# A change to a kernel

A Trainium2 kernel in raw Bass. Each change is traced through the code before it is run; then its result is given, and at the end why.

## The inputs

The reference program's inputs, by name, type and shape:

~~~text
L0_attn_x: float32 [2, 2048, 256]
L0_attn_w_qkv: float32 [768, 256]
L0_attn_b_qkv: float32 [768]
L0_attn_w_o: float32 [256, 256]
L0_attn_b_o: float32 [256]
L0_ffn_W_Q: float32 [256, 256]
L0_ffn_W_K: float32 [256, 256]
L0_ffn_W_O: float32 [256, 256]
L0_ffn_W_inv: float32 [256, 256]
L0_ffn_V_fwd: float32 [8, 256, 64]
L0_ffn_W_fwd: float32 [8, 256, 64]
L0_ffn_U_fwd: float32 [8, 256, 64]
L0_ffn_b_fwd: float32 [8, 256]
L0_ffn_V_inv: float32 [8, 256, 64]
L0_ffn_W_inv_exp: float32 [8, 256, 64]
L0_ffn_U_inv: float32 [8, 256, 64]
L0_ffn_b_inv: float32 [8, 256]
L0_ffn_router_w1: float32 [256, 256]
L0_ffn_router_b1: float32 [256]
L0_ffn_router_w2: float32 [8, 256]
L0_ffn_router_b2: float32 [8]
L0_ffn_alpha_bi: float32 []
L0_ffn_expert_bias: float32 [8]
L1_attn_w_qkv: float32 [256, 768]
L1_attn_b_qkv: float32 [768]
L1_attn_w_out: float32 [256, 256]
L1_attn_b_out: float32 [256]
L1_ffn_weight: float32 [256, 256]
L1_ffn_gate_w: float32 [8, 256]
L1_ffn_lora_U: float32 [8, 16, 256]
L1_ffn_lora_V: float32 [8, 256, 16]
~~~

## The kernel

This version passes the check below. Parts that the changes do not touch are left out, as marked.

~~~python
from contextlib import ExitStack
import concourse.bass as bass
from concourse import mybir
F32 = mybir.dt.float32
F32R = mybir.dt.float32r
BF16 = mybir.dt.bfloat16
I32 = mybir.dt.int32
ALU = mybir.AluOpType
ACT = mybir.ActivationFunctionType
AX = mybir.AxisListType
P = 128
B, T, D, H = 2, 2048, 256, 16
C = D // H
DK = D // P
CH = 512
NCH = T // CH
TT = CH // P
KT = T // P
# ... lines 19 to 21 left out
G = 4
NG = B * H // G
# ... lines 24 to 26 left out
WIN = P + 2 * REACH
# ... lines 28 to 36 left out
def split_matmul(nc, out, stationary, moving, n_k, start, stop):
    last = None
    passes = [(k, s, m) for k in range(n_k) for s, m in ((0, 0), (0, 1), (1, 0))]
    for n, (k, s, m) in enumerate(passes):
        last = nc.tensor.matmul(out, stationary(s, k), moving(m, k), start=start and n == 0,
                                stop=stop and n == len(passes) - 1, skip_group_check=True)
    return last
class Names:
# ... lines 45 to 54 left out
    def ps(self, name, cols):
        return self.ctx.enter_context(self.nc.psum_tensor(f"{self.tag}_{name}", [P, cols], F32))
    def sem(self, name):
        sem = self.nc.alloc_semaphore(name=f"{self.tag}_{name}")
        self.sems.append(sem)
        return sem
def phase_weights(nc, W, I, L):
    with ExitStack() as ctx:
# ... lines 63 to 70 left out
        pos = n.sb("pos", [P, KT], I32)
        posf = n.sb("posf", [P, KT])
        lb = n.sb("lb", [64, 2])
        bank = n.ps("bank", 8 * CH)
# ... lines 75 to 98 left out
        rows = [(W["bqk"][:, l, :], I["b_qkv"][l][0:2 * D].rearrange("(m p) -> p m", p=P)) for l in (0, 1)]
        rows += [(W["bv"][:, l, :], I["b_qkv"][l][2 * D:3 * D].unsqueeze(0).broadcast_to([P, D])) for l in (0, 1)]
        rows += [(W["bo"][:, l, :], I["b_o"][l].unsqueeze(0).broadcast_to([P, D])) for l in (0, 1)]
        rows += [(W["b1"][:], I["router_b1"].rearrange("(m p) -> p m", p=P))]
        rows += [(W["alpha"][:], I["alpha"].unsqueeze(0).broadcast_to([P, 1]))]
        rows += [(lb[32 * r:32 * r + E, j:j + 1], I[k].rearrange("(p o) -> p o", o=1))
                 for r in (0, 1) for j, k in enumerate(("router_b2", "expert_bias"))]
# ... lines 106 to 124 left out
        def _(act):
            def plain_high_part(i):
                g, dst, src, factor = plain[i]
                act.wait_ge(loaded[g], DMA * len(loads[g]))
                nc.scalar.activation(dst(0), src, ACT.Copy, scale=factor).then_inc(plain_high, 1)
            with nc.allow_non_contiguous_dma("biases, a few hundred bytes"):
                for dst, src in rows:
                    act.dma_start(dst, src).then_inc(rows_loaded, DMA)
            for m, dst in ((0, WIQ), (1, WIK)):
                act.wait_ge(product, m + 1)
                nc.scalar.activation(dst[:].rearrange("p k n -> p (k n)"), bank[:, m * CH:(m + 1) * CH],
                                     ACT.Copy).then_inc(high, 1)
            for j in range(N_SPLIT):
                act.wait_ge(product, 3 + j)
                dst = split_target(W, j)
                nc.scalar.activation(dst(0), bank[:, (2 + j % 6) * CH:(3 + j % 6) * CH],
                                     ACT.Copy).then_inc(high, 1)
# ... lines 142 to 145 left out
            for r in range(3):
                rows_of = slice(32 * r, 32 * r + 2 * E)
                last = nc.scalar.activation(W["bO"][rows_of, :], bank[rows_of, 0:D], ACT.Copy)
            last.then_inc(high, 1)
        @block.tensor
        def _(pe):
# ... lines 152 to 154 left out
            for m, src in ((0, WQ), (1, WK)):
                for t in range(DK):
                    for k in range(DK):
                        last = nc.tensor.matmul(bank[:, m * CH + t * D:m * CH + (t + 1) * D],
                                                square["WinvT"][:, k, t * P:(t + 1) * P], src[:, k, :],
                                                start=(k == 0), stop=(k == DK - 1), skip_group_check=True)
# ... lines 161 to 164 left out
            for t in range(DK):
                for r, left in enumerate((WQ, WIQ)):
                    for k in range(DK):
                        o = (2 + j % 6) * CH + r * D
                        last = nc.tensor.matmul(bank[:, o:o + D], left[:, k, t * P:(t + 1) * P],
                                                square["W1T"][:, k, :], start=(k == 0),
                                                stop=(k == DK - 1), skip_group_check=True)
                last.then_inc(product, 1)
                j += 1
            for left, right in ((WQ, "Vf"), (WIQ, "Vi"), (WK, "Wf"), (WIK, "Wi")):
                have(right)
                for t in range(DK):
                    if j >= 6:
                        pe.wait_ge(low, j - 5)
                    for k in range(DK):
                        last = nc.tensor.matmul(bank[:, (2 + j % 6) * CH:(3 + j % 6) * CH],
# ... lines 181 to 185 left out
            for half in range(4):
                u = wide["Uf" if half < 2 else "Ui"]
                pe.wait_ge(low, j - 5)
                for r in range(2):
                    m = 2 * (half % 2) + r
                    for k in range(DK):
                        o = (2 + j % 6) * CH + r * D
                        last = nc.tensor.matmul(bank[:, o:o + D], u[:, k, m * P:(m + 1) * P],
                                                square["WOT"][:, k, :], start=(k == 0),
                                                stop=(k == DK - 1), skip_group_check=True)
                last.then_inc(product, 1)
                j += 1
            for r in range(3):
                for k in range(DK):
                    last = nc.tensor.matmul(bank[32 * r:32 * r + 2 * E, 0:D], bT[:, k, :], square["WOT"][:, k, :],
                                            start=(k == 0), stop=(k == DK - 1), skip_group_check=True)
            last.then_inc(product, 1)
        @block.vector
        def _(dve):
# ... lines 205 to 210 left out
            for j in range(N_SPLIT):
                dve.wait_ge(high, 3 + j)
                dst = split_target(W, j)
                nc.vector.tensor_tensor(dst(1), bank[:, (2 + j % 6) * CH:(3 + j % 6) * CH], f32(dst(0)),
# ... lines 215 to 222 left out
            nc.vector.tensor_tensor(W["bO"][32:32 + 2 * E, :], bank[32:32 + 2 * E, 0:D],
# ... lines 224 to 226 left out
            dve.wait_ge(rows_loaded, DMA * len(rows))
# ... lines 228 to 233 left out
        def _(pool):
# ... lines 235 to 239 left out
            pool.iota(pos[:], [[P, KT]], base=1, channel_multiplier=1).then_inc(drawn, 1)
# ... lines 241 to 279 left out
        last = nc.vector.bn_aggr(L["mean_var"][:, u, t], L["stats"][:, u, t])
# ... lines 281 to 294 left out
def phase_project(nc, W, S, L, x_dram, layer, KQ=None):
    first = layer == 0
    NQ, NV = (2, 1) if first else (4, 2)
    with ExitStack() as ctx:
# ... lines 299 to 369 left out
        def store_parts(sp, i, u):
            c = 2 * i + u
            tok = ds(i * CH, CH)
            for m in range(4):
                wait_apart(sp, rest_ready, NQ + 4 * c + m + 1, passed)
                sp.dma_start(S["halves"][m // 2, u, :, (m % 2) * P:(m % 2 + 1) * P, tok]
# ... lines 376 to 392 left out
        def _(sp):
# ... lines 394 to 415 left out
            with sp.Fori(0, NCH - 1) as i:
# ... lines 417 to 426 left out
        def _(pool):
            with pool.Fori(0, NCH - 1) as i:
# ... lines 429 to 431 left out
        def _(dve):
# ... lines 433 to 503 left out
            with dve.Fori(0, NCH - 1) as i:
# ... lines 505 to 507 left out
        def _(act):
            def turned(i, u):
                c = 2 * i + u
                act.wait_ge(stored[u], chunk_stores * (i + 1))
                for k in range(DK):
                    act.wait_ge(t_ready, c + 1)
                    nc.scalar.activation(xT[:, u, 0, k, :], ps_t[:, k * CH:(k + 1) * CH], ACT.Copy
                                         ).then_inc(t_high, 1)
                if first:
                    for k in range(DK):
                        act.wait_ge(cum_done, cum_seed + DK * c + k + 1)
                        nc.scalar.activation(cT[:, u, 0, k, :], cum[:, k, :], ACT.Copy).then_inc(c_high, 1)
# ... lines 520 to 542 left out
            if first:
                nc.scalar.activation(logT[:], W["ones"][0:64, 0:1].broadcast_to([64, CH]), ACT.Copy).then_inc(logT_clear, 1)
# ... lines 545 to 557 left out
            with act.Fori(0, NCH - 1) as i:
# ... lines 559 to 561 left out
        def _(pe):
# ... lines 563 to 598 left out
            def router_logits(i, u):
# ... lines 600 to 602 left out
                for m in range(DK):
                    for r in range(2):
                        last = nc.tensor.matmul(ps_l[32 * r:32 * r + E, :], W["w2"][:, m, :], gelu[:, r, m, :],
                                                start=(m == 0), stop=(m == DK - 1), skip_group_check=True)
# ... lines 607 to 627 left out
            with pe.Fori(0, NCH - 1) as i:
# ... lines 629 to 631 left out
NIT = NG * NCH
HALF_ROWS = 3 * C
ROW_M0 = HALF_ROWS
SIDE = 64
HALVES_ROWS = [(0, 0, 0), (C, 0, 1), (2 * C, 1, 0)]
PAIR = 2
def load_halves(sp, K, Q, S, kq_loaded, g, par):
    b, f0 = g // NG2, (g % NG2) * G * C
    for side in range(2):
        for row, k_part, q_part in HALVES_ROWS:
            r0 = side * SIDE + row
            def rows_of(which, part, t0, n):
                return S["halves"][which, ds(b, 1), part, ds(f0, G * C), t0:t0 + n].rearrange(
                    "o (s z c) t -> z c (o s) t", s=PAIR, z=2)[side]
            sp.dma_start(f32(K[r0:r0 + C, ds(par * (PAIR * T), PAIR * T)]).rearrange("c (s t) -> c s t", s=PAIR),
                         rows_of(1, k_part, 0, T)).then_inc(kq_loaded, DMA)
            for qc in range(NCH):
                dst = Q[r0:r0 + C, ds(par * (PAIR * T) + qc * PAIR * CH, PAIR * CH)]
                sp.dma_start(f32(dst).rearrange("c (s t) -> c s t", s=PAIR), rows_of(0, q_part, qc * CH, CH)
                             ).then_inc(kq_loaded, DMA)
HALVES_LOADS = 2 * len(HALVES_ROWS) * (1 + NCH)
def halves_rows(S, which, part, side, slots, t0, n):
    f0 = slots.start * 2 * C
    return S["halves"][which, 0:1, part, f0:f0 + (slots.stop - slots.start) * 2 * C, t0:t0 + n].rearrange(
        "o (s z c) t -> z c (o s) t", z=2, c=C)[side]
def load_first_keys(sp, K, S, slot, done):
    for side in range(2):
        for row, k_part, q_part in HALVES_ROWS:
            r0 = side * SIDE + row
            sp.dma_start(f32(K[r0:r0 + C, slot * T:(slot + 1) * T]).rearrange("c (s t) -> c s t", s=1),
                         halves_rows(S, 1, k_part, side, slice(slot, slot + 1), 0, T)).then_inc(done, DMA)
def load_first_queries(eng, Q, S, qc, done):
    for side in range(2):
        for row, k_part, q_part in HALVES_ROWS:
            r0 = side * SIDE + row
            eng.dma_start(f32(Q[r0:r0 + C, qc * PAIR * CH:(qc + 1) * PAIR * CH]).rearrange("c (s t) -> c s t", s=PAIR),
                          halves_rows(S, 0, q_part, side, slice(0, PAIR), qc * CH, CH)).then_inc(done, DMA)
FIRST_LOADS = 2 * len(HALVES_ROWS)
HALF_FT = KR // P
def load_turned(sp, S, xT, cT, done, b, t0):
    for part in range(2):
        for k in range(DK):
            for tile, key in ((xT, "xT"), (cT, "cT")):
                sp.dma_start(f32(tile[:, part, k, :]), S[key][b, part, k, :, t0:t0 + CH]).then_inc(done, DMA)
def load_weights(sp, S, wb, done, half, b, t0):
    src = S["w"].rearrange("(f z) b t -> z f b t", z=2)
    for z in range(2):
        each = src[z, half * HALF_FT:(half + 1) * HALF_FT, b, t0:t0 + CH]
        sp.dma_start(wb[z * R:(z + 1) * R],
                     each.unsqueeze(0).broadcast_to([R, HALF_FT, CH])).then_inc(done, DMA)
# ... lines 682 to 688 stand in the diff
    TURN = NU - EARLY + 2
# ... lines 690 to 702 stand in the diff
        return p * ROUND / NPOS + UNIT_LAG if p < NPOS else 2 * ROUND
    def values_due(v):
        return (v + 1) * ROUND / KT + LAG if v < KT - LATE else 2 * ROUND
    def unit_at(p):
        s = EARLY + (p if p < TURN else p - 1)
        return 1 + s // NU, s % NU
    with ExitStack() as ctx:
        n = Names(nc, ctx, "a0")
        K = n.sb("K", [P, 2 * LONG], F32R)
        Q = n.sb("Q", [P, 2 * LONG], F32R)
        V = n.sb("V", [P, KT, G * VC])
        prob = n.sb("prob", [P, RINGP, CH])
        maxes = n.sb("maxes", [P, 2, PAIR, TT, NCH])
        neg_max = n.sb("neg_max", [P, G * TT])
        m_parts = n.sb("m_parts", [G * TT, 2, P], F32R)
        oT = n.sb("oT", [P, CH])
        recip = n.sb("recip", [P, TT, G])
        o_out = n.sb("o_out", [P, TT, G, C])
        WAT = 4
        w_turns = [(b, i) for b in range(B) for i in range(NCH)]
        r_top, r_total, r_inv = (prob[:, t, 0:B * KT * 2] for t in range(3))
        ps_a = n.ps("ps_a", 4 * CH)
        ps_s = n.ps("ps_s", 3 * CH)
        ps_o = n.ps("ps_o", CH)
        passed = n.sem("passed")
        rows_set = n.sem("rows_set")
        kq_loaded = n.sem("kq_loaded")
        k_first = [n.sem(f"k_first{slot}") for slot in range(PAIR)]
        q_first = n.sem("q_first")
        router_step = n.sem("router_step")
        router_exp = n.sem("router_exp")
        w_turned = n.sem("w_turned")
        w_copied = n.sem("w_copied")
        w_stored = n.sem("w_stored")
# ... lines 737 to 745 left out
        exp_done = n.sem("exp_done")
        pv_done = n.sem("pv_done")
        oT_ready = n.sem("oT_ready")
        o_turned = n.sem("o_turned")
# ... lines 750 to 760 left out
        def _(sp):
            for slot in range(PAIR):
                load_first_keys(sp, K, S, slot, k_first[slot])
            for qc in range(1, NCH):
                load_first_queries(sp, Q, S, qc, kq_loaded)
# ... lines 766 to 769 left out
            load_halves(sp, K, Q, S, kq_loaded, 1, 1)
            def values(g):
                for q in range(4):
                    wait_apart(sp, pv_done, KT * (NCH * g) + 4 * (q + 1), passed)
                    load_v(sp, g, q)
            with sp.Fori(1, NG - 1) as g:
                values(g)
                wait_apart(sp, kq_loaded, HALVES_LOADS * DMA * (g + 1), passed)
                load_halves(sp, K, Q, S, kq_loaded, g + 1, (g + 1) % 2)
# ... lines 779 to 783 left out
        def _(pool):
            def store_maxima(c):
                pool.wait_ge(m_low, c + 1)
                for side in range(2):
                    for part in range(2):
                        row = side * SIDE + ROW_M0 + part
                        dst = Q[row:row + 1, ds((c % (2 * NCH)) * (PAIR * CH), PAIR * CH)]
# ... lines 791 to 801 left out
            with pool.Fori(0, NIT - 1) as it:
                store_maxima(it + 1)
                store_output(it)
            store_output(NIT - 1)
            store_output(NIT)
            pool.wait_ge(o_stored, DMA * (NIT + 2))
        @block.vector
        def _(dve):
            def bank_of(it, p):
                return ((1 + it + p) % 2) * 2 * CH
            def split_maxima(c, o):
                dve.wait_ge(mT_ready, c + 1)
                if not isinstance(c, int) or c > 0:
                    dve.wait_ge(m_loaded, 4 * DMA * c)
                turned = ps_a[0:G * TT, o:o + P]
                nc.vector.tensor_copy(m_parts[:, 0, :], turned).then_inc(m_high, 1)
                dve.wait_ge(m_high, c + 1)
                nc.vector.tensor_tensor(m_parts[:, 1, :], turned, f32(m_parts[:, 0, :]), ALU.subtract
                                        ).then_inc(m_low, 1)
            def maximum(c, k, o):
                slot, qt, kc = k // (TT * NCH), (k // NCH) % TT, k % NCH
                if k == 0 and (not isinstance(c, int) or c > 0):
                    dve.wait_ge(nm_ready, c)
                dve.wait_ge(a_ready, NU * c + k + 1)
                nc.vector.tensor_reduce(maxes[:, :, slot, qt, kc],
                                        ps_a[:, o:o + 2 * CH].rearrange("p (z k) -> p z k", z=2), AX.X, ALU.max
                                        ).then_inc(a_done, 1)
            def whole_maxima(c):
                dve.wait_ge(a_done, 2 + NU * (c + 1))
                if not isinstance(c, int) or c > 0:
                    dve.wait_ge(mT_ready, c)
                nc.vector.tensor_reduce(neg_max[:], maxes[:].rearrange("p z s q k -> p (z s q) k"),
                                        AX.X, ALU.max, negate=True).then_inc(nm_ready, 1)
            def normalise(it, o):
                dve.wait_ge(o_turned, it + 1)
                turned = ps_a[:, o + CH:o + 2 * CH].rearrange("p (a h w) -> p a h w", a=TT, h=G)
                nc.vector.reciprocal(recip[:], turned[:, :, :, C]).then_inc(o_recip, 1)
                dve.wait_ge(o_recip, it + 1)
                dve.wait_ge(o_stored, DMA * (it + 1))
                nc.vector.tensor_tensor(o_out[:], turned[:, :, :, 0:C],
                                        recip[:].unsqueeze(3).broadcast_to([P, TT, G, C]), ALU.mult
                                        ).then_inc(o_done, 1)
            def iteration(it, parity, more):
                for p in range(NPOS):
                    if p == TURN:
                        split_maxima(it + 1, bank_of(parity, p))
                        normalise(it, bank_of(parity, p))
                        continue
                    step, k = unit_at(p)
                    if step == 1 or more:
                        maximum(it + step, k, bank_of(parity, p))
                    if k == NU - 1:
                        whole_maxima(it + 1)
            nc.vector.memset(ps_o[:], 0.0).then_inc(o_clear, 1)
            dve.sem_inc(a_done, 2)
            dve.sem_inc(o_done, 1)
            router_weights_vector(nc, dve, W, r_top, r_total, r_inv, router_step, router_exp)
            dve.wait_ge(router_step, 7)
            for k in range(NU):
                maximum(0, k, bank_of(0, k))
            whole_maxima(0)
            for p in range(TURN - 2, NPOS):
                if p == TURN:
                    split_maxima(0, bank_of(1, p))
                else:
                    maximum(1, unit_at(p)[1], bank_of(1, p))
            with dve.Fori(0, NIT // 2 - 1) as i:
                iteration(2 * i, 0, True)
                iteration(2 * i + 1, 1, True)
            iteration(NIT - 2, 0, False)
            normalise(NIT - 1, bank_of(0, 1))
            normalise(NIT, bank_of(0, 0))
# ... lines 874 to 891 stand in the diff
                nc.scalar.activation(oT[:], ps_o[:], ACT.Copy).then_inc(oT_ready, 1)
            load_first_queries(act, Q, S, 0, q_first)
            for side in range(2):
                for row in range(2):
                    r = side * SIDE + ROW_M0 + row
                    act.dma_start(f32(K[r:r + 1, :]), W["ones"][:, 0:2 * LONG // P]).then_inc(rows_set, DMA)
            act.sem_inc(exp_done, 2)
            router_weights_scalar(nc, act, W, router_step, router_exp)
            nc.scalar.activation(oT[:], W["ones"][:, 0:1].broadcast_to([P, CH]), ACT.Copy).then_inc(oT_ready, 1)
            for w in range(len(w_turns)):
                act.wait_ge(w_turned, w + 1)
                nc.scalar.activation(prob[0:2 * E, WAT + w, :], ps_o[0:2 * E, :], ACT.Copy).then_inc(w_copied, 1)
            act.wait_ge(w_copied, len(w_turns))
            act.dma_start(S["w"].rearrange("e b t -> e (b t)"),
                          prob[0:2 * E, WAT:WAT + len(w_turns), :].rearrange("p w t -> p (w t)")).then_inc(w_stored, DMA)
            act.wait_ge(w_stored, DMA)
            for j in range(NJ):
                exponential(0, 0, j)
            with act.Fori(0, NIT // 2 - 1) as i:
                for r in (1, 2):
                    for j in range(NJ):
                        exponential(2 * i + r, r % 2, j)
                        if j == COPY_AT:
                            copy_output(2 * i + r - 1)
            for j in range(NJ):
                exponential(NIT - 1, 1, j)
                if j == COPY_AT:
                    copy_output(NIT - 2)
            copy_output(NIT - 1)
        @block.tensor
        def _(pe):
            def bank_of(r, p):
                return ((1 + r + p) % 2) * 2 * CH
            def bank_free(it, p):
                passed_by = p - 1 - (1 if TURN <= p - 2 else 0)
                pe.wait_ge(a_done, 2 + NU * (it + 1) + EARLY + passed_by)
            def maximum_scores(c, r, k, o):
                slot, qt, kc = k // (TT * NCH), (k // NCH) % TT, k % NCH
                half, qc = ((r // NCH) % 2) * LONG, r % NCH
                for side in range(2):
                    rows = slice(side * SIDE, side * SIDE + HALF_ROWS)
                    q0 = half + (qc * PAIR + slot) * CH + qt * P
                    k0 = half + slot * T + kc * CH
                    last = nc.tensor.matmul(ps_a[:, o + side * CH:o + (side + 1) * CH], Q[rows, q0:q0 + P],
                                            K[rows, k0:k0 + CH], start=True, stop=True)
                last.then_inc(a_ready, 1)
            def turn_maxima(c, o):
                pe.wait_ge(nm_ready, c + 1)
                nc.tensor.transpose(ps_a[0:G * TT, o:o + P], neg_max[:], W["ident"][:]).then_inc(mT_ready, 1)
            def turn_output(it, o):
                pe.wait_ge(oT_ready, it + 1)
                for a in range(TT):
                    last = nc.tensor.transpose(ps_a[:, o + CH + a * P:o + CH + (a + 1) * P],
                                               oT[:, a * P:(a + 1) * P], W["ident"][:])
# ... lines 946 to 961 stand in the diff
                    pe.wait_ge(v_loaded[kt // 4], DMA * ((it - r) // NCH + r // NCH + 1))
                if kt == 0:
                    pe.wait_ge(oT_ready, it + 1)
                pe.wait_ge(exp_done, 2 + NJ * it + group_of(G * kt + G - 1) + 1)
                for h in range(G):
                    ring = (STEP * (r % 2) + G * kt + h) % RINGP
                    last = nc.tensor.matmul(ps_o[h * VW:h * VW + VC, :], V[:, kt, h * VC:(h + 1) * VC],
                                            prob[:, ring, :], start=(kt == 0), stop=(kt == KT - 1),
                                            skip_group_check=True)
                last.then_inc(pv_done, 1)
            def iteration(it, r, more, turn, before):
                def unit(p):
                    o = bank_of(r, p)
                    if p == TURN:
                        if more:
                            bank_free(it, p)
                        elif turn:
                            pe.wait_ge(a_done, 2 + NU * NIT)
                        if turn:
                            turn_maxima(it + 1, o)
                            turn_output(it, o)
                        else:
                            pe.wait_ge(o_done, it + 1)
                            turn_output(it, bank_of(0, 1))
                        return
                    step, k = unit_at(p)
                    if (step == 1 and turn) or (step == 2 and more):
                        if k == 0 and (r + 2) % NCH == 0:
                            pe.wait_ge(kq_loaded, HALVES_LOADS * DMA * ((it - r) // NCH + (r + 2) // NCH + 1))
                        bank_free(it, p)
                        if p == TURN + 2:
                            pe.wait_ge(m_low, it + 2)
                            pe.wait_ge(o_done, it + 2)
                        maximum_scores(it + step, r + step, k, o)
                pe.wait_ge(m_loaded, 4 * DMA * (it + 1))
                p, v = 0, -LATE
                for j in range(NJ):
                    scores(it, r, j)
                    until = clock_of(j + 1) if j + 1 < NJ else 2 * ROUND
                    while min(unit_due(p), values_due(v)) < until:
                        if unit_due(p) <= values_due(v):
                            unit(p)
                            p += 1
                            continue
                        if v >= 0:
                            add_values(it, r, v)
                        elif before:
                            add_values(it - 1, r - 1 if r else 2 * NCH - 1, KT + v)
                        v += 1
                assert p == NPOS and v == KT - LATE
            def turn_weights(w):
# ... lines 1013 to 1017 left out
                for t in range(TT):
                    last = nc.tensor.transpose(ps_o[0:2 * E, t * P:(t + 1) * P],
# ... lines 1020 to 1023 left out
            pe.sem_inc(pv_done, KT)
# ... lines 1025 to 1042 left out
            for r in range(2 * NCH):
                iteration(r, r, True, True, r > 0)
            for it in range(2 * NCH, NIT - 2 * NCH):
                iteration(it, it % (2 * NCH), True, True, True)
            for r in range(2 * NCH):
                it = NIT - 2 * NCH + r
                iteration(it, r, it < NIT - 2, it < NIT - 1, True)
            for v in range(KT - LATE, KT):
                add_values(NIT - 1, 2 * NCH - 1, v)
            pe.wait_ge(o_done, NIT + 1)
            turn_output(NIT, bank_of(0, 0))
BAND_BUFS = 3
BAND_LONG = PAIR * T
HALF_T = T // 2
# ... lines 1057 to 1059 left out
def band_buffers(n, rows):
    KQ = {"K": n.sb("K", [P, BAND_BUFS * BAND_LONG], F32R), "Q": n.sb("Q", [P, BAND_BUFS * BAND_LONG], F32R),
# ... lines 1062 to 1066 left out
    KQ["xT"] = [KQ["K"][:, o:o + each].rearrange("p (a k t) -> p a k t", a=2, k=DK) for o in at]
    KQ["x"] = [rows[:, 0], rows[:, 1]]
    return KQ
def load_pairs(eng, S, which, side, g, slot, t0, t1, dst, done):
    f0 = (g % NG2) * G * C + (2 * slot + side) * C
    if which:
        src = S["halves"][1, g // NG2, 0, f0:f0 + C, t0:t1].unsqueeze(1).broadcast_to([C, 2, t1 - t0])
    else:
        src = S["halves"][0, g // NG2, :, f0:f0 + C, t0:t1].rearrange("a c t -> c a t")
    eng.dma_start(dst, src).then_inc(done, DMA)
def load_singles(eng, S, which, side, g, t0, t1, dst, done):
    b, f0 = g // NG2, (g % NG2) * G * C
    src = S["halves"][which, b:b + 1, which, f0:f0 + G * C, t0:t1].rearrange(
        "o (s z c) t -> z c (o s) t", s=PAIR, z=2)[side]
    eng.dma_start(dst, src).then_inc(done, DMA)
def load_keys(eng, S, KQ, side, g, t0, t1, slot, done):
    K, base, r0 = KQ["K"], (g % BAND_BUFS) * BAND_LONG, side * SIDE
    if slot < PAIR:
        dst = f32(K[r0:r0 + 2 * C, base + slot * T + t0:base + slot * T + t1])
        load_pairs(eng, S, 1, side, g, slot, t0, t1, dst, done)
    else:
        dst = f32(K[r0 + 2 * C:r0 + 3 * C, base:base + BAND_LONG]).rearrange("c (s t) -> c s t", s=PAIR)
        load_singles(eng, S, 1, side, g, t0, t1, dst[:, :, t0:t1], done)
def load_queries(eng, S, KQ, side, g, half, slot, done):
    Q, r0, t0 = KQ["Q"], side * SIDE, half * HALF_T
    if slot < PAIR:
        q0 = query(g, slot, t0)
        load_pairs(eng, S, 0, side, g, slot, t0, t0 + HALF_T, f32(Q[r0:r0 + 2 * C, q0:q0 + HALF_T]), done)
    else:
        q0 = query(g, 0, t0)
        dst = f32(Q[r0 + 2 * C:r0 + 3 * C, q0:q0 + PAIR * HALF_T]).rearrange("c (s t) -> c s t", s=PAIR)
# ... lines 1098 to 1123 left out
def phase_attend_band(nc, W, S, KQ, x_dram):
    scale = 1.0 / C ** 0.5
    LONG, BUFS = BAND_LONG, BAND_BUFS
    STEPS = NG * KT
    UNITS = NG * KT * PAIR
    HALF_QT = KT // 2
    HALF_UNITS = HALF_QT * PAIR
    AHEAD = 32
    LAG = 3
    BANKS = 3
    RING = 6
# ... lines 1135 to 1142 left out
    def unit_of(a):
        g, rest = a // (KT * PAIR), a % (KT * PAIR)
# ... lines 1145 to 1156 left out
    def pieces(s):
        lo, hi, first, _ = window(s % KT)
        out = []
        for c in range(lo // CH, (hi - 1) // CH + 1):
            q0, q1 = max(lo, c * CH), min(hi, (c + 1) * CH)
            touches = [t for t in range(KT) if window(t)[0] < (c + 1) * CH and window(t)[1] > c * CH]
            out.append((NCH * (s // KT) + c, q0 - c * CH, q1 - c * CH, first + q0 - lo,
                        s % KT == touches[0], s % KT == touches[-1]))
# ... lines 1165 to 1167 left out
    with ExitStack() as ctx:
        n = Names(nc, ctx, "a1")
        K, Q, kq_early, kq_loaded = (KQ[name] for name in ("K", "Q", "early", "loaded"))
        V = n.sb("V", [P, 2, KT, G * VC])
        prob = n.sb("prob", [P, RING, 2, PAIR, WIN])
# ... lines 1173 to 1176 left out
        oT = n.sb("oT", [P, 2, CH])
        recip = n.sb("recip", [P, 2, TT, G])
        o_out = n.sb("o_out", [P, 2, TT, G, C])
        ps_s = n.ps("ps_s", BANKS * CH)
        ps_a = n.ps("ps_a", BANKS * CH)
        ps_o = n.ps("ps_o", 2 * CH)
# ... lines 1183 to 1193 left out
        exp_done = n.sem("exp_done")
        mask_done = n.sem("mask_done")
        pv_done = n.sem("pv_done")
        oT_ready = n.sem("oT_ready")
        o_turned = n.sem("o_turned")
# ... lines 1199 to 1208 left out
        def _(sp):
            def store_maxima(h):
                q0 = query(h // 2, 0, (h % 2) * HALF_T)
                wait_apart(sp, m_low, h + 1, passed)
                for side in range(2):
                    for part in range(2):
                        row, k = side * SIDE + ROW_M0 + part, side * HALF_UNITS
                        sp.dma_start(f32(Q[row:row + 1, q0:q0 + PAIR * HALF_T]),
# ... lines 1217 to 1221 left out
            def prefetch(g, k):
                wait_apart(sp, s_ready, 2 * (KT * g + 2 * k + 2), passed)
# ... lines 1224 to 1235 left out
            for g in range(NG):
# ... lines 1237 to 1249 left out
                if 0 < g < NG - 1:
                    wait_apart(sp, pv_done, KT * g, passed)
# ... lines 1252 to 1257 left out
        def _(pool):
            def mask(s):
                lo, hi, first, last = window(s % KT)
                pool.wait_ge(exp_done, 2 * (s + 1))
                left = prob[:, s % RING, :, :, first:P].rearrange("p z s q -> p (z s) q")
                pool.affine_select(out=left, in_=left, compare_op=ALU.is_ge, fill=0.0, base=first,
                                   pattern=[[0, G], [1, P - first]], channel_multiplier=-1).then_inc(mask_done, 1)
                right = prob[:, s % RING, :, :, P:last].rearrange("p z s q -> p (z s) q")
# ... lines 1266 to 1270 left out
        def _(dve):
            def maximum(a):
                g, qt0, slot, side = unit_of(a)
                h, bank = half_of(a), (position["unit", a] % BANKS) * CH
# ... lines 1275 to 1277 left out
                for x in range(2):
                    _, _, first, last = window(qt0 + x)
                    k = side * HALF_UNITS + slot * HALF_QT + (qt0 + x) % HALF_QT
                    o = bank + x * WIN
# ... lines 1282 to 1299 left out
            def normalise(cc):
                dve.wait_ge(o_turned, cc + 1)
                turned = ps_o[:, (cc % 2) * CH:(cc % 2 + 1) * CH].rearrange("p (a h w) -> p a h w", a=TT, h=G)
# ... lines 1303 to 1316 left out
            nc.vector.memset(ps_o[:], 0.0).then_inc(o_clear, 1)
            for a in range(AHEAD):
                unit(a)
            for s in range(STEPS + LAG + 2):
                for a in (2 * s + AHEAD, 2 * s + AHEAD + 1):
                    unit(a)
                if s % 2 == 1 and LAG + 1 < s:
                    for earlier in (s - LAG - 2, s - LAG - 1):
# ... lines 1325 to 1327 left out
        def _(act):
            def exponential(s, side):
                _, _, first, last = window(s % KT)
                act.wait_ge(s_ready, 2 * s + side + 1)
                if s >= RING:
                    act.wait_ge(pv_done, s - RING + 1)
                bank = ((2 * s + side) % BANKS) * CH
                scores = ps_s[:, bank:bank + CH].rearrange("p (r q) -> p r q", r=PAIR)
                nc.scalar.activation(prob[:, s % RING, side, :, first:last], scores[:, :, first:last], ACT.Exp,
                                     scale=scale).then_inc(exp_done, 1)
            def copy_output(cc, s):
                act.wait_ge(pv_done, s + 1)
                if cc > 1:
                    act.wait_ge(o_turned, cc - 1)
                nc.scalar.activation(oT[:, cc % 2], ps_o[:, (cc % 2) * CH:(cc % 2 + 1) * CH], ACT.Copy
                                     ).then_inc(oT_ready, 1)
            for side in range(2):
                for row in range(2):
                    r = side * SIDE + ROW_M0 + row
                    act.dma_start(f32(K[r:r + 1, :]), W["ones"][:, 0:BUFS * LONG // P]).then_inc(rows_set, DMA)
            for k in range(PARTS):
                load_next(act, S, KQ, 1, 1, k)
            for s in range(STEPS + LAG + 1):
                if s < STEPS:
                    exponential(s, 0)
                    exponential(s, 1)
                    g, k = s // KT, s % KT // 2
                    if s % 2 == 1 and k < PARTS and g + 2 < NG:
                        load_next(act, S, KQ, 1, g + 2, k)
                if s % 2 == 0 and LAG < s:
                    for earlier in (s - LAG - 1, s - LAG):
                        for cc in ends_at(earlier):
                            copy_output(cc, earlier)
        @block.tensor
        def _(pe):
# ... lines 1363 to 1369 left out
            def maximum_scores(a):
                g, qt0, slot, side = unit_of(a)
                p = position["unit", a]
                if a % (KT * PAIR) == 0:
# ... lines 1374 to 1381 left out
                rows = slice(side * SIDE, side * SIDE + HALF_ROWS)
                for x in range(2):
                    lo, hi, first, last = window(qt0 + x)
                    o = (p % BANKS) * CH + x * WIN
                    last_mm = nc.tensor.matmul(ps_a[:, o + first:o + last],
                                               Q[rows, query(g, slot, (qt0 + x) * P):][:, 0:P],
                                               K[rows, base + lo:base + hi], start=True, stop=True,
                                               skip_group_check=True)
# ... lines 1390 to 1401 left out
            def scores(s, side):
                g, kt, u = s // KT, s % KT, 2 * s + side
# ... lines 1404 to 1409 left out
                if u >= BANKS:
                    pe.wait_ge(exp_done, u - BANKS + 1)
                rows = slice(side * SIDE, side * SIDE + ROW_M0 + 2)
                for slot in range(PAIR):
                    o = (u % BANKS) * CH + slot * WIN
                    k0 = base + slot * T + kt * P
                    for q0, q1 in ((lo, min(hi, HALF_T)), (max(lo, HALF_T), hi)):
                        if q0 < q1:
                            c0 = o + first + q0 - lo
                            last_mm = nc.tensor.matmul(ps_s[:, c0:c0 + q1 - q0], K[rows, k0:k0 + P],
                                                       Q[rows, query(g, slot, q0):][:, 0:q1 - q0],
                                                       start=True, stop=True, skip_group_check=True)
                last_mm.then_inc(s_ready, 1)
            def add_values(s):
                g, kt = s // KT, s % KT
# ... lines 1425 to 1427 left out
                for cc, q0, q1, c0, begins, ends in pieces(s):
# ... lines 1429 to 1431 left out
                    for h in range(G):
                        last_mm = nc.tensor.matmul(ps_o[h * VW:h * VW + VC, o + q0:o + q1],
                                                   V[:, g % 2, kt, h * VC:(h + 1) * VC],
                                                   prob[:, s % RING, h % 2, h // 2, c0:c0 + q1 - q0],
                                                   start=begins, stop=ends, skip_group_check=True)
                last_mm.then_inc(pv_done, 1)
            def turn_output(cc):
                o = (cc % 2) * CH
                pe.wait_ge(oT_ready, cc + 1)
                for a in range(TT):
                    last_mm = nc.tensor.transpose(ps_o[:, o + a * P:o + (a + 1) * P],
                                                  oT[:, cc % 2, a * P:(a + 1) * P], W["ident"][:])
                last_mm.then_inc(o_turned, 1)
# ... lines 1445 to 1448 left out
            for s in range(STEPS + LAG + 2):
# ... lines 1450 to 1453 left out
                if s % 2 == 0 and LAG < s < STEPS + LAG:
                    for earlier in (s - LAG - 1, s - LAG):
                        add_values(earlier)
                if s % 2 == 1 and LAG + 1 < s:
                    for earlier in (s - LAG - 2, s - LAG - 1):
# ... lines 1459 to 1463 left out
def router_weights_scalar(nc, act, W, step, exp_done):
    act.wait_ge(step, 2)
    nc.scalar.activation(W["logits"][:].rearrange("p b t r e -> p (b t r e)"),
                         W["logits"][:].rearrange("p b t r e -> p (b t r e)"), ACT.Exp
                         ).then_inc(exp_done, 1)
def router_weights_vector(nc, dve, W, top, total, inv, step, exp_done):
    groups = B * KT * 2
# ... lines 1471 to 1475 left out
    dve.wait_ge(exp_done, 1)
# ... lines 1477 to 1481 left out
    nc.vector.tensor_tensor(per_token, per_token,
                            W["inv_n"][:].unsqueeze(1).unsqueeze(3).broadcast_to([P, B, KT, 2]),
# ... lines 1484 to 1489 left out
def phase_combine_experts(nc, W, S, X, L, x_dram, out_dram):
# ... lines 1491 to 1498 left out
    with ExitStack() as ctx:
        n_ = Names(nc, ctx, "c0")
# ... lines 1501 to 1517 left out
        ps_s = n_.ps("ps_s", 2 * CH)
# ... lines 1519 to 1540 left out
        exp_done = n_.sem("exp_done")
# ... lines 1542 to 1547 left out
        def s_region(t):
            o = (t % 2) * CH + (t // 2) * D
            return ps_s[:, o:o + D]
# ... lines 1551 to 1553 left out
        def _(sp):
# ... lines 1555 to 1562 left out
            def rows(x, c):
                return x[batch(c), tokens(c), :].rearrange("(t p) d -> p t d", p=P)
            def load_normed(c):
                sp.dma_start(xn[:], rows(S["xn"], c)).then_inc(xn_loaded, DMA)
            def load_residual(c):
                sp.dma_start(x_io[:, c % 2], rows(x_dram, c)).then_inc(x_loaded[c % 2], DMA)
            def store_rows(c):
                wait_apart(sp, x1_done, 2 + TT * (c + 1), passed)
                sp.dma_start(rows(out_dram, c), x_io[:, c % 2]).then_inc(stored[c % 2], DMA)
# ... lines 1572 to 1611 left out
        def _(pe):
# ... lines 1613 to 1640 left out
            def out_experts(c, t):
# ... lines 1642 to 1646 left out
                nc.tensor.matmul(g_region(t), wT[:, t * P:(t + 1) * P], W["bO"][:], start=True, stop=False,
                                 skip_group_check=True)
                for ft in range(FT):
                    if t == 0:
                        pe.wait_ge(p_low, FT * c + ft + 1)
                    for s, m in ((0, 0), (0, 1), (1, 0)):
                        last = nc.tensor.matmul(g_region(t), pT[:, s, ft, t * P:(t + 1) * P], W["UO"][:, m, ft, :],
                                                start=False, stop=(ft == FT - 1 and s == 1), skip_group_check=True)
# ... lines 1655 to 1665 left out
        def _(act):
            def weights_high(c):
# ... lines 1668 to 1670 left out
                nc.scalar.activation(wT[:], wS[:], ACT.Copy).then_inc(w_high, 1)
            def product_high(c, ft):
# ... lines 1673 to 1675 left out
                nc.scalar.activation(pT[:, 0, ft, :], wp[:, ft % 2, :], ACT.Copy).then_inc(p_high, 1)
            def attention_high(c, t):
                act.wait_ge(m_ready, TT * c + t + 1)
                nc.scalar.activation(aT[:, t, 0, :], s_region(t), ACT.Copy).then_inc(a_high, 1)
            def gate_tanh(c, t):
# ... lines 1681 to 1684 left out
                nc.scalar.activation(th[:], g_region(t), ACT.Tanh).then_inc(exp_done, 1)
# ... lines 1686 to 1695 left out
        def _(dve):
# ... lines 1697 to 1722 left out
            for c in range(CHUNKS):
# ... lines 1724 to 1733 left out
                for t in range(TT):
# ... lines 1735 to 1737 left out
                    gate_steps(nc, dve, n, sums[:, n % 2], sums[:, n % 2], (bias_done, n + 1), gate[:, n % 2],
                               th[:], s_region(t), g_region(t), exp_done, step, out_read, x1_done)
# ... lines 1740 to 1771 left out
def gate_steps(nc, dve, n, s_sum, bias, bias_ready, gate, half_tanh, ps_s, ps_g, exp_done, step, out_read, x1_done):
    dve.wait_ge(exp_done, n + 1)
    dve.wait_ge(*bias_ready)
    nc.vector.tensor_tensor(s_sum, ps_s, bias, ALU.add).then_inc(step, 1)
# ... lines 1776 to 1783 left out
def phase_combine_lora(nc, W, S, KQ, x_dram, out_dram):
    NGT = E1 + E1 * R1
    with ExitStack() as ctx:
        n_ = Names(nc, ctx, "c1")
# ... lines 1788 to 1818 left out
        exp_done = n_.sem("exp_done")
# ... lines 1820 to 1912 left out
        def _(act):
            def softmax(i, j):
# ... lines 1915 to 1917 left out
                nc.scalar.activation(ge[:], ps_gt[:, gt:gt + E1], ACT.Exp, bias=neg_top[:], accum_out=total[:]
                                     ).then_inc(ge_done, 1)
            def copies(i, j):
# ... lines 1921 to 1924 left out
                nc.scalar.activation(turned[:, j % 2, 0, :], ps_m[:, o:o + D + P], ACT.Copy).then_inc(high, 1)
            def exponential(i, j):
# ... lines 1927 to 1930 left out
                nc.scalar.activation(eg[:, j % 2], ps_out[:, g:g + D], ACT.Tanh
                                     ).then_inc(exp_done, 1)
# ... lines 1933 to 1946 left out
        def _(dve):
# ... lines 1948 to 1976 left out
            def body(i, more):
                for j in range(TILES_BODY):
# ... lines 1979 to 1986 left out
                    gate_steps(nc, dve, n, sums[:, slot], W["bo"][:, 1], (x1_done, n + 1),
                               gate[:, slot], eg[:, slot], ps_out[:, g + D:g + 2 * D],
                               ps_out[:, g:g + D], exp_done, step, out_read, x1_done)
# ... lines 1990 to 2008 left out
def recurrent_blocks(nc, I, out):
    with ExitStack() as ctx:
# ... lines 2011 to 2019 left out
        S = {
            "xn": nc.dram_tensor("s_xn", [B, T, D], F32).ap(),
            "x1": nc.dram_tensor("s_x1", [B, T, D], F32).ap(),
            "xT": nc.dram_tensor("s_xT", [B, 2, DK, P, T], F32).ap(),
            "w": nc.dram_tensor("s_w", [2 * E, B, T], F32).ap(),
            "cT": nc.dram_tensor("s_cT", [B, 2, DK, P, T], F32).ap(),
            "halves": nc.dram_tensor("s_halves", [2, B, 2, D, T], F32).ap(),
            "v": nc.dram_tensor("s_v", [B, NG2, P, KT, G * VC], F32).ap(),
            "att": nc.dram_tensor("s_att", [NIT + 1, CH, G * C], F32).ap(),
        }
        n2 = Names(nc, ctx, "k2")
        X = {"xT": n2.sb("xT", [P, 2, DK, CH], F32R), "cT": n2.sb("cT", [P, 2, DK, CH], F32R),
             "wb": n2.sb("wb", [P, HALF_FT, CH]), "kt_loaded": n2.sem("kt_loaded"),
             "wb_loaded": n2.sem("wb_loaded")}
        rows = X["wb"][:].rearrange("p (u k) (z d) -> p u (k z) d", u=2, d=D)
        L1 = row_buffers(n2, rows)
        with ExitStack() as first_layer:
            n0 = Names(nc, first_layer, "k0")
            W.update({
# ... lines 2039 to 2041 left out
                "inv_n": n0.sb("inv_n", [P, KT]), "logits": n0.sb("logits", [P, B, KT, 2, E]),
            })
            with ExitStack() as first_projection:
# ... lines 2045 to 2050 left out
                L0 = row_buffers(n1, rows)
# ... lines 2052 to 2055 left out
        KQ = band_buffers(Names(nc, ctx, "k3"), rows)
# ... lines 2057 to 2082 left out
def kernel(**inputs):
# ... lines 2084 to 2087 left out
    arrays, I = {}, {}
    for name, a in layouts({k: np.asarray(v) for k, v in inputs.items()}).items():
        arrays[f"in_{name}"] = a
        I[name] = nc.dram_tensor(f"in_{name}", a.shape, mybir.dt.from_np(a.dtype), kind="ExternalInput").ap()
    for pair in ("b_qkv", "b_o"):
        I[pair] = (I[f"{pair}_0"], I[f"{pair}_1"])
# ... lines 2094 to 2097 left out
~~~

## The check

Each version is built for the chip and then run in the instruction-level simulator with its race detector on. The run must end, and the outputs must be finite and agree with the reference within bounds. A version can fail by a data race, a semaphore race, a deadlock, NaN or inf, wrong values, a read of memory that it has not written, or a refusal by the build. The simulator fills memory that was never written with NaN and refuses most reads of bytes that still belong to an earlier tile. The race detector takes semaphore waits and drains, with what follows from them, as order. Queue order serves between TensorE's matmuls and transposes, except in the row-tile case below; on another engine it does not order a compute instruction's write after an earlier compute instruction's read, whatever the distance. It also counts as data races, when nothing orders them, two engines on one PSUM bank and 32-partition quadrant, reads included; two matmuls from different row tiles of one tiling mode into one bank and quadrant; and two Pool instructions in which different Q7 cores both read or both write the same 16 partitions, the cores being counted from each operand's start partition. A wait on an engine's compute instruction covers its earlier compute instructions. Most reads of SBUF or PSUM bytes last written under another tensor's name are refused, padding included.

## Change 1, to the kernel above

~~~diff
--- before.py
+++ after.py
@@ -682,7 +682,8 @@
 def phase_attend_full(nc, W, S, X):
     scale = 1.0 / D ** 0.5
     TILES_IT = G * KT
-    NJ = 2 * (TILES_IT // 3) + 1
+    HALF = CH // 2
+    NJ = (2 * TILES_IT + 2) // 3
     NU = PAIR * TT * NCH
     EARLY = 9
     NPOS = NU + 1
@@ -690,13 +691,18 @@
     RINGP = 12
     STEP = TILES_IT + 2
     LONG = PAIR * T
-    def tiles_of(j):
-        t = 3 * (j // 2) + (2 if j % 2 else 0)
-        return [t, t + 1] if j % 2 == 0 and t + 1 < TILES_IT else [t]
+    def halves_of(j):
+        return range(3 * j, min(3 * j + 3, 2 * TILES_IT))
+    def pieces_of(j):
+        out = []
+        for t in sorted({h // 2 for h in halves_of(j)}):
+            mine = [h % 2 for h in halves_of(j) if h // 2 == t]
+            out.append((t, mine[0] * HALF, (mine[-1] + 1) * HALF))
+        return out
     def group_of(t):
-        return 2 * (t // 3) + (1 if t % 3 == 2 else 0)
+        return (2 * t + 1) // 3
     def clock_of(j):
-        return 12 * ((j + 1) // 2) + 7 * (j // 2)
+        return 9 * j
     ROUND = clock_of(NJ)
     UNIT_LAG, LAG, LATE, COPY_AT = 1, 24, 1, 2
     def unit_due(p):
@@ -874,18 +880,17 @@
         @block.scalar
         def _(act):
             def exponential(it, parity, j):
-                t = tiles_of(j)
+                halves = halves_of(j)
                 act.wait_ge(s_ready, NJ * it + j + 1)
-                last = t[-1]
+                last = halves[-1] // 2
                 if last >= RINGP:
                     act.wait_ge(pv_done, KT * (it + 1) + (last - RINGP) // G + 1)
                 else:
                     act.wait_ge(pv_done, KT * it + min(last + STEP - RINGP, TILES_IT - 1) // G + 1)
-                ring = (STEP * parity + t[0]) % RINGP
-                bank = 2 * CH if j % 2 else 0
-                nc.scalar.activation(prob[:, ring:ring + len(t), :].rearrange("p r q -> p (r q)"),
-                                     ps_s[:, bank:bank + len(t) * CH], ACT.Exp, scale=scale
-                                     ).then_inc(exp_done, 1)
+                c0 = ((STEP * parity) % RINGP * 2 + halves[0]) % (2 * RINGP) * HALF
+                cols, bank = len(halves) * HALF, (j % 2) * 3 * HALF
+                nc.scalar.activation(prob[:].rearrange("p r q -> p (r q)")[:, c0:c0 + cols],
+                                     ps_s[:, bank:bank + cols], ACT.Exp, scale=scale).then_inc(exp_done, 1)
             def copy_output(it):
                 act.wait_ge(pv_done, KT * (it + 2))
                 act.wait_ge(o_turned, it + 1)
@@ -946,16 +951,17 @@
                 last.then_inc(o_turned, 1)
             def scores(it, r, j):
                 half, qc = ((r // NCH) % 2) * LONG, r % NCH
-                bank = 2 * CH if j % 2 else 0
+                o = (j % 2) * 3 * HALF
                 pe.wait_ge(exp_done, 2 + NJ * it + max(j - 1, 0))
-                for x, t in enumerate(tiles_of(j)):
+                for t, c0, c1 in pieces_of(j):
                     kt, h = t // G, t % G
                     side, slot = h % 2, h // 2
                     rows = slice(side * SIDE, side * SIDE + ROW_M0 + 2)
                     k0 = half + slot * T + kt * P
                     q0 = half + (qc * PAIR + slot) * CH
-                    last = nc.tensor.matmul(ps_s[:, bank + x * CH:bank + (x + 1) * CH], K[rows, k0:k0 + P],
-                                            Q[rows, q0:q0 + CH], start=True, stop=True)
+                    last = nc.tensor.matmul(ps_s[:, o:o + c1 - c0], K[rows, k0:k0 + P],
+                                            Q[rows, q0 + c0:q0 + c1], start=True, stop=True, skip_group_check=True)
+                    o += c1 - c0
                 last.then_inc(s_ready, 1)
             def add_values(it, r, kt):
                 if kt % 4 == 0 and r % NCH == 0:
~~~

### Trace

1. The diff, in order.
   - Constants: `HALF = CH // 2` = 256, and `NJ = (2 * TILES_IT + 2) // 3`.
   - Index helpers: `tiles_of` becomes `halves_of` and `pieces_of`. `group_of` and `clock_of` change. `ROUND` follows them.
   - ACT `exponential`: new columns in `prob` (c0) and `ps_s` (bank), one activation of up to 768 columns. It touches `s_ready`, `pv_done` and `exp_done`.
   - PE `scores`: one or two matmuls into `ps_s` at `o = (j % 2) * 3 * HALF`. The `exp_done` wait is unchanged, and `skip_group_check=True` is added.

2. Counts. TILES_IT = 4*16 = 64, so there are 128 halves.
   - New NJ = 130//3 = 43; old NJ = 2*21+1 = 43. Semaphore totals of `exp_done` and `s_ready` per iteration are unchanged.
   - j=0 has halves 0,1,2. j=1 has 3,4,5. j=21 has 63,64,65. j=42 has 126,127.
   - ROUND = 387, where the old value was 12*21+7*21 = 399. The unit and value schedules scale with ROUND.

3. Pieces.
   - j=0: (0, 0, 512) goes to columns 0..511, and (1, 0, 256) to 512..767.
   - j=1: (1, 256, 512) goes to 768..1023, and (2, 0, 512) to 1024..1535.
   - j=21: t=31 second half, then t=32 in full, at the same columns as j=1.
   - j=42: t=63 in full at 0..511.
   - Does a matmul cross a 512-column bank? Boundaries are 512 and 1024, and no piece crosses either. Each piece starts and stops its own group, so a cleared written-bit elsewhere in the bank spoils no partial sum.

4. Ring in `prob`. ACT writes half column ((STEP*parity)%12*2 + halves[0]) % 24.
   - STEP%12 = 6, so the offset is 0 or 12. Both are multiples of 3, as is 24, so three halves never wrap past the end.
   - `add_values` reads slot (STEP*(r%2)+t)%12, which is the same place. For parity 1 and tile 0 the writer starts at half 12, slot 6, and the reader uses 66%12 = 6. Values land where they are read.
   - `group_of(3)` = 7//3 = 2, and tile 3 ends in half 7, which is in group 2. `group_of(63)` = 127//3 = 42. The readiness wait covers both halves.

5. Ring reuse.
   - For `last` >= 12, the wait covers the tile at last-12. For j=8 (halves 24..26), last = 13, so the wait is for KT*(it+1)+1, which covers tiles 0 to 3. Slots of tiles 0 and 1 are free then.
   - For `last` < 12, the former occupant is tile last+54 of the previous iteration. For j=0, last=1, the wait is 55//4+1 = 14 value steps, covering tile 55. This closes.

6. Could the new clock deadlock?
   - exp 4 of an iteration has last=7, so it needs value step 15 of the previous one. That step (v=-1) is due at 24, after scores(2) at 18 and before scores(3) at 27. scores(6) is the first to need exp 4.
   - Mid-round, exp j needs the value step for about (1.5j-11)/4, due near 9.07j-18. scores(j+2) sits at 9j+18, later on the queue. At j=42 the sides are about 363 and 396.
   - `add_values(kt)` is due at 24.2*(kt+1)+24, and its last scores group at about 24kt+21, which is earlier. No cycle appears in the printed lines.

7. Banks of `ps_s`, which holds 1536 fp32 columns, three 2 KiB banks: 0..511, 512..1023 and 1024..1535.
   - Before, even j used banks 0 and 1 and odd j used bank 2, so neighbouring groups were disjoint.
   - Now even j uses 0..767, odd j uses 768..1535. Bank 1 holds the end of every full even group and the start of every odd group.
   - The question is whether PE can write bank 1 for group j while ACT reads bank 1 for group j-1.

8. The wait in `scores` is `pe.wait_ge(exp_done, 2 + NJ * it + max(j - 1, 0))`, and ACT seeds the count with `act.sem_inc(exp_done, 2)`.
   - it=0, j=1: the wait is for 2, which the seed alone satisfies. exp 0 need not be done.
   - j=2: the wait is for 3, exp 0 done, exp 1 open.
   - j=21: the wait is for 22, exps 0 to 19 done, exp 20 open.
   - So `scores(j)` is ordered after exp j-2 and not after exp j-1.
   - exp 0 reads columns 0..767 on all 128 partitions, released by `s_ready` 1. scores(1) writes 768..1023 on 128 partitions, K[rows, k0:k0+P] giving M=128. Both are in bank 1, all quadrants.

9. Does another wait between scores(0) and scores(1) order them?
   - Between clock 0 and 9 the while loop issues units only. The first value step is due at 24. Units wait on `a_done`, which DVE raises from `maximum`, and that waits on `a_ready` and `nm_ready`, neither raised by ACT's exp. `kq_loaded` at k == 0 is a load. p stays far below TURN = 32-9+2 = 25, so `oT_ready` is not met here.
   - `m_loaded` stands before scores(0), hence before exp 0.
   - Later value steps wait for exponentials well behind the scores just issued. For kt=0, due at 48.2, after scores(5), the wait covers exps 0 to 2 only.
   - Nothing closes the pair. The Trainium skill's PSUM page says two different engines on one bank and 32-partition quadrant collide even at disjoint columns, with no arbitration by the hardware.

10. A second conflict in bank 1, PE against PE.
   - `rows` spans side*64 to side*64+50, so side 0 and side 1 are different row tiles.
   - scores(1) writes tile 1 (h=1, side 1) in bank 1. scores(2) writes halves 6,7 of tile 3 in bank 0 and half 8 of tile 4 (h=0, side 0) in bank 1.
   - Its wait is for exp 0, which proves scores(0) done but not scores(1). The same skill page leaves different row tiles in one bank to software. Queue order does not serve there, so this pair is open too.

11. Legality of operands: the ACT read of 768 PSUM columns spans two banks, where the old code read 1024 across two. `prob[:].rearrange("p r q -> p (r q)")` is contiguous. F32R matmuls of 256 and 512 columns stay within one bank. No build refusal shows in these lines, and no new memory is added.

12. Weighing. Arithmetic, ring placement and progress hold. The shared middle bank fails with no ordering: ACT's exp of group j-1 against PE's scores of group j, from j=1 of the first iteration onward, plus the row-tile pair from j=2. The detector judges by semaphore order, so the first pair should be reported whatever the schedule. The forecast is a data race by PSUM bank conflict in `ps_s`.

Verdict before the run: it fails with a data race (chance of passing: 3 in 100).

### Result

The version failed with a data race.

~~~text
PsumBankConflict: PSUM bank conflict (core 0): Activation READ(a0_ps_s) and the earlier PE WRITE(a0_ps_s) both use PSUM bank 5, partitions 0-31, and nothing orders them: the earlier instruction is PE instruction #878 and engine Activation is only synchronized with PE instructions through #875.
Prior Instruction I-3676 :  PE Matmult wait:S[a0_exp_done]>=2 out=[dt.float32@a0_ps_s_set+768:[[1536, 128], [1, 256]]] in=[dt.float32r@a0_Q_set+524544:[[8192, 50], [1, 256]], dt.float32r@a0_K_set+524288:[[8192, 50], [1, 128]]] start_tensor_calc=True stop_tensor_calc=True tile_size=(64, 128) tile_position=(64, 0) 
Current Instruction I-2705 : ACT Activation wait:S[a0_pv_done]>=14 out=[dt.float32@a0_prob_set:[[6144, 128], [1, 768]]] in=[dt.float32@a0_ps_s_set:[[1536, 128], [1, 768]], 0, 0.0625, 0] func=ActivationFunctionType.Exp  update:S[a0_exp_done]++1
~~~

## Trying a fix

Steps 7 to 10 found it: Activation's exp 0 reads columns 0..767, PE #878 writes from +768, both in bank 5, `ps_s`'s middle bank. Its `a0_exp_done`>=2 is the seed. A repair can hold only the half-tile write for exp j-1, whole tile first, which also orders the row tiles.

~~~diff
--- before.py
+++ after.py
@@ -952,7 +952,9 @@
             def scores(it, r, j):
                 half, qc = ((r // NCH) % 2) * LONG, r % NCH
-                o = (j % 2) * 3 * HALF
                 pe.wait_ge(exp_done, 2 + NJ * it + max(j - 1, 0))
-                for t, c0, c1 in pieces_of(j):
+                for t, c0, c1 in sorted(pieces_of(j), key=lambda piece: piece[1] - piece[2]):
+                    o = (t * CH + c0) % (3 * CH)
+                    if c1 - c0 == HALF:
+                        pe.wait_ge(exp_done, 2 + NJ * it + j)
                     kt, h = t // G, t % G
                     side, slot = h % 2, h // 2
@@ -962,5 +964,4 @@
                     last = nc.tensor.matmul(ps_s[:, o:o + c1 - c0], K[rows, k0:k0 + P],
                                             Q[rows, q0 + c0:q0 + c1], start=True, stop=True, skip_group_check=True)
-                    o += c1 - c0
                 last.then_inc(s_ready, 1)
             def add_values(it, r, kt):
~~~

Every half tile falls in the middle bank and now follows exp j-1, hence `scores(j-1)` too; whole tiles keep banks 0 and 2, freed by exp j-2. Columns match the reader's. The new risk is a deadlock: exp 4 needs the value step due at 24, placed before `scores(3)`, and later exps also find theirs queued before the next scores. A hidden second fault in left-out lines remains possible but unlikely. Chance of passing: 88 in 100.

The patched version passed the check.

The pass bears out the cause: ordering alone was missing, and columns, counts and progress hold. The patch cures the fault. For `j` from 1 to 41 the added wait is exactly the missing order, and at `j` = 0 it repeats the first wait. Group 42 is one whole tile in bank 0 and needs no added wait. It gives up the overlap of the half-tile matmul with exp j-1; whole tiles keep theirs, and the 768-column groups stay. It was not run on a chip. The printed lines show no other place to mend.

## Why change 1 failed

The rule is the one on the Trainium skill's PSUM page: TensorE writing and ScalarE reading one bank and quadrant together raise an error even at disjoint columns, and reads come back wrong. A chip overlapping the two would be harmed; not run. Before the change even groups used two whole banks and odd groups the third, so a wait two groups back was enough.

The trace in hindsight. The forecast was right. Steps 7 to 9 decided it, and they hold. Step 2 is false: "the old value was 12*21+7*21 = 399". With NJ = 43, the old `clock_of` gives 12*22 + 7*21 = 411; nothing later used it. Step 5 is false for two values of `last`: at 10 and 11, tile last+54 would be 64 or 65, which does not exist. The former occupants are tiles 52 and 53, and the wait, capped at tile 63, covers them. The row-tile pair of step 10 follows from the code, but no run reported it by itself. The patched version closes it too, since exp j-1 comes after all of `scores(j-1)`. Its pass supports the progress argument of step 6, under one more wait than that step considered. No deciding step rested on left-out lines.

To carry over. When PSUM groups are repacked at half-bank granularity under an unchanged two-back wait, list the 2 KiB banks of each parity. Where neighbouring groups in flight share a bank and a 32-partition quadrant of it, the writes there must be ordered against the reader of the group just before, by a wait or by another chain of waits. Column ranges that do not overlap are not enough.
